# A change to a kernel

A Trainium2 kernel in raw Bass. Each change is traced through the code before it is run; then its result is given, and at the end why.

## The inputs

From the reference program:

~~~python
kernel_name = 'mk_seq_postln_d2_jaxref_r4_2f2ebc'
~~~

The reference program's inputs, by name, type and shape:

~~~text
L0_attn_x: float32 [8, 512, 256]
L0_attn_past_kv: float32 [16, 16, 16]
L0_attn_W_qkv: float32 [256, 768]
L0_attn_gn_weight: float32 [16]
L0_attn_gn_bias: float32 [16]
L0_ffn_W_fc: float32 [1024, 256]
L0_ffn_ln_w: float32 [1024]
L0_ffn_ln_b: float32 [1024]
L0_ffn_W_proj: float32 [256, 1024]
L1_attn_Wq: float32 [256, 256]
L1_attn_Wk: float32 [256, 256]
L1_attn_Wv: float32 [256, 256]
L1_attn_lambda_params: float32 [4]
L1_attn_g1: float32 [256]
L1_attn_g2: float32 [16]
L1_attn_g3: float32 [256]
L1_attn_W1: float32 [256, 256]
L1_attn_W2: float32 [256, 256]
L1_ffn_w_router: float32 [256, 8]
L1_ffn_wi: float32 [8, 256, 1024]
L1_ffn_wo: float32 [8, 1024, 256]
~~~

## The kernel

This version passes the check below. Parts that the changes do not touch are left out, as marked.

~~~python
from contextlib import ExitStack
import numpy as np
import concourse.bass as bass
from concourse import mybir
F32 = mybir.dt.float32
F32R = mybir.dt.float32r
BF16 = mybir.dt.bfloat16
I32 = mybir.dt.int32
U32 = mybir.dt.uint32
ALU = mybir.AluOpType
ACT = mybir.ActivationFunctionType
AX = mybir.AxisListType
P = 128
BATCH, SEQ, DIM = 8, 512, 256
TOKENS = BATCH * SEQ
TILES = TOKENS // P
TPB = SEQ // P
KD = DIM // P
HEADS, HD = 16, 16
HPK = P // HD
HID = 1024
NH = HID // P
LN_EPS = 1e-5
# ... lines 24 to 29 left out
GROUPS = UNIT // P
HALF = 64
RING = 3
RUN = 4
ROWS4 = DIM // RUN
EXPERTS, CAP, TOPK, MGROUPS = 8, 160, 2, 2
TPG = TILES // MGROUPS
# ... lines 37 to 43 stand in the diff
    gamma = 1.0 - 2.0 ** (-5.0 - np.arange(HEADS, dtype=np.float64))
    p = np.arange(P)
    parts = {}
# ... lines 47 to 61 left out
    parts["first"] = np.tile(EXPERTS - np.arange(EXPERTS), (P, 1))
    parts["firsthalf"] = (p % HD < HD // 2).astype(np.float64)[:, None]
    parts["sums"] = np.stack([(p // 32 % 2 == k) / (32.0 * HID) for k in range(2)], 1)
    parts["rmseps"] = np.full((P, 1), RMS_EPS)
# ... lines 66 to 72 stand in the diff
    at, where = 0, {}
    for name, a in parts.items():
        where[name] = (at, a.shape[1])
        at += a.shape[1]
    return np.concatenate([a for a in parts.values()], 1).astype(np.float32), where
LAYER0_CONSTS = ("block", "decay", "qdecay", "kdecay", "tiledecay", "even", "odd")
# ... lines 79 to 81 left out
class Signal:
    def __init__(self, net, ctx, name, head=0):
        self.sem = ctx.enter_context(net.nc.semaphore(name))
        self.head = head
        net.signals.append(self.sem)
        if head:
            net.nc.sync.sem_inc(self.sem, head)
    def after(self, count):
        return count + self.head
class Steps:
    def __init__(self, sem):
        self.sem, self.base, self.k = sem, 0, 0
    def done(self, more=0):
        self.k += more
        return self.base + self.k
    def enter(self, i, per):
        self.entry, self.per = self.base + self.k, per
        self.base, self.k = self.entry + i * per, 0
    def leave(self, times):
        assert self.k == self.per, (self.k, self.per)
        self.base, self.k = self.entry + times * self.per, 0
class Net:
    def __init__(self, nc, ctx, args):
        self.nc, self.args, self.ctx = nc, args, ctx
        self.sb = lambda name, shape, dt=F32: ctx.enter_context(nc.sbuf_tensor(name, shape, dt))
        self.passed = ctx.enter_context(nc.semaphore("passed"))
        self.passed_act = ctx.enter_context(nc.semaphore("passed_act"))
        self.passed_pool = ctx.enter_context(nc.semaphore("passed_pool"))
        self.x_res = self.sb("x_res", [P, TILES, DIM])
        self.w1T = self.sb("w1T", [P, KD, DIM])
        self.w2T = self.sb("w2T", [P, KD, DIM])
# ... lines 113 to 122 stand in the diff
        for name, (at, n) in WHERE.items():
# ... lines 124 to 140 left out
        self.signals = []
        self.par_in, self.g_in, self.wr_in = (Signal(self, ctx, n) for n in ("par_in", "g_in", "wr_in"))
        self.signals = []
# ... lines 144 to 146 left out
def retention(net, ctx):
    nc, a = net.nc, net.args
    def sb(name, shape, dt=F32):
        return ctx.enter_context(nc.sbuf_tensor("r_" + name, shape, dt))
# ... lines 151 to 157 stand in the diff
    rT, yT, square = sb("rT", [P, KD, SEQ]), sb("yT", [P, KD, SEQ]), sb("square", [P, P])
    xin = [sb(f"xin{i}", [P, DIM]) for i in range(4)]
    two = range(2)
# ... lines 161 to 191 left out
    xT_ready = sig("xT_ready")
# ... lines 193 to 217 left out
    rstd_ready = sig("rstd_ready")
# ... lines 219 to 225 stand in the diff
        with sp.Fori(0, BATCH) as b:
            for t in range(TPB):
                sp.wait_ge(x_turned.sem, x_turned.after(b * TPB + (t + 1 - 4)))
                sp.wait_ge(x_kept.sem, x_kept.after(b * TPB + (t + 1 - 4)))
                sp.dma_start(xin[t][:, :], x_rows[bass.ds(b * TPB + t, 1), :, :].rearrange("a p d -> (a p) d"))\
                    .then_inc(x_in[t].sem, 16)
    @block.gpsimd
    def _(pool):
# ... lines 234 to 250 left out
        steps = Steps(pool_step.sem)
# ... lines 252 to 469 left out
        steps = Steps(dve_step.sem)
# ... lines 471 to 516 left out
        scale, shift, tmp = (gaff[:, j, :] for j in range(3))
# ... lines 518 to 539 left out
        def add_rows(b, t):
            i = b * TPB + t
            dve.wait_ge(back_made.sem, back_made.after(i + 1))
            dve.wait_ge(x_kept.sem, x_kept.after(i + 1))
            dve.tensor_tensor(y1[t][:, :], pB[t % 2], flat(i), ALU.add).then_inc(back_taken.sem, 1)
            dve.wait_ge(back_taken.sem, back_taken.after(i + 1))
            dve.bn_stats(bst[:, t, :], y1[t][:, :]).then_inc(steps.sem, 1)
            dve.wait_ge(steps.sem, steps.done(1))
            dve.sem_inc(net.passed, 1)
            dve.bn_aggr(mv[:, t, :], bst[:, t, :]).then_inc(mv_ready.sem, 1)
        def norm_rows(b, t):
            i = b * TPB + t
            dve.wait_ge(rstd_ready.sem, rstd_ready.after(i + 1))
            dve.tensor_scalar(flat(i), y1[t][:, :], mv[:, t, 0:1], rstd[:, t:t + 1], ALU.subtract, ALU.mult)
# ... lines 554 to 585 left out
def rstd_of(pool, steps, out, var, eps, net, scale=1.0):
    pool.sem_inc(net.passed_pool, 1)
    pool.tensor_scalar(out, var, scale, eps, ALU.mult, ALU.add).then_inc(steps.sem, 1)
    pool.wait_ge(steps.sem, steps.done(1))
    return pool.tensor_tensor(out, out, net.table["minushalf"][:, 0:out.shape[1]], ALU.pow)
def batches(eng, body, steps=None, per=0):
# ... lines 592 to 602 left out
class Phase:
    def __init__(self, net, ctx, prefix):
        self.net, self.ctx, self.prefix = net, ctx, prefix
    def sb(self, name, shape, dt=F32):
        return self.ctx.enter_context(self.net.nc.sbuf_tensor(f"{self.prefix}_{name}", shape, dt))
# ... lines 608 to 614 stand in the diff
    raw_fc = ph.sb("raw_fc", [P, NH, DIM])
    raw_pj = ph.sb("raw_pj", [P, KD, HID])
# ... lines 617 to 628 left out
    sums, total, quant, turned, taken, step = (ph.sig(n) for n in ("sums", "total", "quant", "turned", "taken", "step"))
# ... lines 630 to 632 left out
        banks.append(([(sq[n], m, k) for k in range(KD) for m in range(KD)], dst))
# ... lines 634 to 647 left out
    block = ctx.enter_context(nc.Block())
# ... lines 649 to 666 left out
        for dst, src in ((net.gnw, "L0_attn_gn_weight"), (net.gnb, "L0_attn_gn_bias")):
# ... lines 668 to 679 left out
    def _(act):
        for n in range(SQUARES):
            dst = banks[n][1]
            act.wait_ge(turned.sem, turned.after(n + 1))
            nc.scalar.activation(dst, shaped(bank_of(n), dst), ACT.Copy).then_inc(taken_act.sem, 1)
    @block.vector
    def _(dve):
        steps = Steps(step.sem)
# ... lines 688 to 701 left out
        for j, raw in enumerate((raw_fc, raw_pj)):
# ... lines 703 to 727 left out
        for n, (blocks, _) in enumerate(banks):
# ... lines 729 to 746 left out
def ternary_ffn(net, ctx):
    nc = net.nc
    ph = Phase(net, ctx, "f")
    two, four = range(2), range(4)
# ... lines 751 to 754 left out
# ... lines 755 to 761 stand in the diff
    pS = ph.ps("pS", [P, SEQ])
    pB = pS[:, 0:TPB * 2].rearrange("p (t s) -> p t s", s=2)
    turned, xh_ready, xl_ready = (ph.sig(n) for n in ("turned", "xh_ready", "xl_ready"))
    up_made, gelued, high, split, squared = ph.sig("up_made"), ph.sig("gelued", 2), ph.sig("high"), ph.sig("split", NH), ph.sig("squared")
    down_made, y_taken = ph.sig("down_made", 4), ph.sig("y_taken", 2 * TPB)
    summed, sums_kept, sums_made, sums_taken = ph.sig("summed", 2), ph.sig("sums_kept"), ph.sig("sums_made"), ph.sig("sums_taken")
# ... lines 768 to 783 stand in the diff
# ... lines 784 to 786 left out
            mm.then_inc(turned.sem, 1)
# ... lines 788 to 876 left out
    def _(pool):
        steps = Steps(pool_step.sem)
        def inner(b):
            pool.wait_ge(var_ready.sem, var_ready.after(b + 1))
            rstd_of(pool, steps, rs[:, :], var[:, :], LN_EPS, net).then_inc(rs_ready.sem, 1)
        def outer(b):
            pool.wait_ge(rows_ready.sem, rows_ready.after(b + 1))
            rstd_of(pool, steps, yrs[:, :], ymv[:, :, 1], LN_EPS, net).then_inc(yrs_ready.sem, 1)
            pool.wait_ge(yrs_ready.sem, yrs_ready.after(b + 1))
            mean_square = net.q_rs[:, b * TPB:(b + 1) * TPB]
            pool.tensor_tensor(mean_square, yrs[:, :], yrs[:, :], ALU.mult).then_inc(steps.sem, 1)
            pool.wait_ge(steps.sem, steps.done(1))
            pool.tensor_tensor(mean_square, mean_square, ymv[:, :, 1], ALU.mult).then_inc(steps.sem, 1)
            pool.wait_ge(steps.sem, steps.done(1))
            rstd_of(pool, steps, mean_square, mean_square, RMS_EPS, net).then_inc(q_rs_ready.sem, 1)
        for b in range(BATCH):
            inner(b)
            outer(b)
# ... lines 895 to 901 stand in the diff
        def low_part(b, c):
            n = NH * b + c
            dve.wait_ge(high.sem, high.after(n + 1))
# ... lines 905 to 941 left out
        def norm(b):
            dve.wait_ge(yrs_ready.sem, yrs_ready.after(b + 1))
            for t in range(TPB):
                ins = dve.tensor_scalar(net.x_res[:, b * TPB + t, :], y[:, t, :], ymv[:, t, 0:1], yrs[:, t:t + 1], ALU.subtract, ALU.mult)
            ins.then_inc(steps.sem, 1)
            dve.wait_ge(steps.sem, steps.done(1))
# ... lines 948 to 968 left out
def attention_inputs(net, ctx):
    nc, a = net.nc, net.args
    ph = Phase(net, ctx, "q")
    two = range(2)
    held = lambda name, shape, dt=F32: net.projections.enter_context(nc.sbuf_tensor(name, shape, dt))
    net.ring = [held(f"t_ring{i}", [P, GROUPS * HEADS // RUN, HALF * RUN]) for i in range(RING)]
    net.q = [held(f"t_q{i}", [P, HEADS, HALF]) for i in two]
    own, net.signals = net.signals, []
    net.ring_zeroed = Signal(net, net.projections, "ring_zeroed")
    net.ring_in = [Signal(net, net.projections, f"ring_in{i}") for i in range(RING)]
    net.q_in = [Signal(net, net.projections, f"q_in{i}") for i in two]
    net.signals = own
# ... lines 981 to 992 left out
# ... lines 993 to 1006 stand in the diff
        for b in range(BATCH):
            for n in range(3):
                sp.wait_ge(item_ready.sem, item_ready.after(ITEMS * b + KD * (n + 1)))
                if n == 0:
                    sp.dma_start(net.q_dram[:, b * SEQ:(b + 1) * SEQ].rearrange("(k p) t -> p k t", p=P), res_q).then_inc(stored[n].sem, 16)
# ... lines 1012 to 1087 left out
        steps = Steps(step.sem)
# ... lines 1089 to 1091 left out
        def norm(b, p):
            if not isinstance(b, int) or b >= 2:
                dve.wait_ge(turned.sem, turned.after(b - 1))
                dve.sem_inc(net.passed, 1)
            for t in range(TPB):
                ins = dve.tensor_scalar(xn[p][:, t, :], tile_of(net, b * TPB + t), net.q_rs[:, bass.ds(b * TPB + t, 1)], None, ALU.mult)
            ins.then_inc(xn_ready.sem, 1)
# ... lines 1099 to 1137 left out
        first = (m // 2 * GROUPS + j) * P + m % 2 * HALF
        src = net.q_dram.rearrange("(h e) t -> e h t", e=HD)[:, :, first:first + HALF]
        sp.dma_start(net.q[m % 2][j * HD:(j + 1) * HD, :, :], src).then_inc(net.q_in[m % 2].sem, 16)
def load_diagonal(net, sp, part, m, i):
    runs = HEADS // RUN
    for j in range(GROUPS):
        first = ((m // 2 * GROUPS + j) * P + m % 2 * HALF) * RUN
        src = net.kv_dram[part].rearrange("(a p) t -> p a t", p=HD)[:, :, first:first + HALF * RUN]
# ... lines 1146 to 1150 left out
def per_token_attention(net, ctx):
    nc, a = net.nc, net.args
    ph = Phase(net, ctx, "t")
    two = range(2)
# ... lines 1155 to 1171 left out
        ph.sig(n, 4) for n in ("a_made", "a_taken", "t_made", "t_taken", "o_made", "o_taken", "u_made", "u_taken"))
    w_made, w_squared, w_scaled, summed = (ph.sig(n, 2) for n in ("w_made", "w_squared", "w_scaled", "summed"))
# ... lines 1174 to 1180 stand in the diff
        for m in range(1, CHUNKS):
            if m >= 2:
                sp.wait_ge(a_made.sem, a_made.after(SETS * (m - 1)))
                load_queries(net, sp, m)
                sp.wait_ge(o_made.sem, o_made.after(SETS * (m - 1)))
                load_keys(net, sp, m)
            sp.wait_ge(a_made.sem, a_made.after(SETS * m))
            load_values(net, sp, m)
    @block.tensor
    def _(pe):
# ... lines 1191 to 1295 left out
        steps = Steps(step.sem)
# ... lines 1297 to 1372 left out
def attention_mlp_and_route(net, ctx):
    nc, a = net.nc, net.args
    ph = Phase(net, ctx, "m")
    net.wi = [net.sb(f"wi{i}", [P, KD, HID]) for i in range(2)]
    net.wo = [net.sb(f"wo{i}", [P, NH, DIM]) for i in range(2)]
    own, net.signals = net.signals, []
# ... lines 1379 to 1384 stand in the diff
    ac = ph.sb("ac", [P, TPB, DIM])
# ... lines 1386 to 1390 left out
    yst, ymv, yrs = ph.sb("yst", [P, TPB, 6]), ph.sb("ymv", [P, TPB, 2]), ph.sb("yrs", [P, TPB])
# ... lines 1392 to 1397 left out
    copied, turned, aT_ready = (ph.sig(n) for n in ("copied", "turned", "aT_ready"))
    h_made, gelued, y_made, y_taken = ph.sig("h_made"), ph.sig("gelued"), ph.sig("y_made", 2), ph.sig("y_taken", 2)
    s_ready, mv_ready, yrs_ready, xn_ready = (ph.sig(n) for n in ("s_ready", "mv_ready", "yrs_ready", "xn_ready"))
    z_turned, xT_ready, l_made, l_taken = ph.sig("z_turned", 2), ph.sig("xT_ready", 1), ph.sig("l_made", 1), ph.sig("l_taken", 1)
    step, pool_step = ph.sig("step"), ph.sig("pool_step")
    lg = net.lg
    pr, s8, tmp = ph.sb("pr", [P, TILES, EXPERTS]), ph.sb("s8", [P, TILES, EXPERTS]), ph.sb("tmp", [P, TILES, EXPERTS])
    m1 = ph.sb("m1", [P, TILES])
# ... lines 1406 to 1413 stand in the diff
    slots, sources = (route[:, at - KEPT:at - KEPT + n] for at, n in (WHERE["slots"], WHERE["sources"]))
# ... lines 1415 to 1420 stand in the diff
        body(0, False, True)
        with eng.Fori(1, GB) as b:
# ... lines 1423 to 1425 left out
            if steps:
# ... lines 1427 to 1444 stand in the diff
        def base(b):
            pool.wait_ge(y_taken.sem, y_taken.after(2 * b))
            pool.sem_inc(net.passed_pool, 1)
# ... lines 1448 to 1465 left out
    def _(pe):
# ... lines 1467 to 1509 left out
        def count(g, kept):
            pe.wait_ge(mask_ready.sem, mask_ready.after(g + 1))
            pe.wait_ge(l_taken.sem, l_taken.after(kept))
            chosen = mask[:, g, :, :, :].rearrange("p k t e -> p (k t) e")
            pe.matmul(pC, tri[:, :], chosen.rearrange("p n e -> p (n e)"), start=True, stop=False, skip_group_check=True)
            for n in range(PAIRS - 1):
                behind = PAIRS - 1 - n
# ... lines 1517 to 1519 left out
        def ids(g):
            if g == 0:
                pe.wait_ge(xT_ready.sem, xT_ready.after(2 * BATCH))
            pe.wait_ge(given_ready.sem, given_ready.after(g + 1))
            for n in range(PAIRS):
# ... lines 1525 to 1532 stand in the diff
                turn_x(b - 1, 0)
            if behind:
# ... lines 1535 to 1554 left out
    def _(act):
# ... lines 1556 to 1594 left out
        all_batches(act, body)
# ... lines 1596 to 1601 stand in the diff
        def rows(b):
# ... lines 1603 to 1616 left out
        def norm(b):
            dve.wait_ge(yrs_ready.sem, yrs_ready.after(b + 1))
            dve.wait_ge(z_turned.sem, z_turned.after(2 * b))
            for t in range(TPB):
                ins = dve.tensor_scalar(xn[:, t, :], y[:, t, :], ymv[:, t, 0:1], yrs[:, t:t + 1], ALU.subtract, ALU.mult)
            ins.then_inc(xn_ready.sem, 1)
            for t in range(TPB):
                ins = dve.tensor_scalar(tile_of(net, b * TPB + t), y[:, t, :], ymv[:, t, 0:1], yrs[:, t:t + 1], ALU.subtract, ALU.mult)
            ins.then_inc(x_kept.sem, 1)
            dve.wait_ge(x_kept.sem, x_kept.after(b + 1))
# ... lines 1627 to 1629 left out
        def choose(g):
# ... lines 1631 to 1646 left out
            for k in range(TOPK):
# ... lines 1648 to 1658 left out
                if k < TOPK - 1:
                    dve.scalar_tensor_tensor(out=prg, in0=chosen, scalar=-2.0, in1=prg, op0=ALU.mult, op1=ALU.add).then_inc(steps.sem, 1)
                    dve.wait_ge(steps.sem, steps.done(1))
            dve.sem_inc(mask_ready.sem, 1)
        def give(g):
# ... lines 1664 to 1670 stand in the diff
                .then_inc(p_taken.sem, 1)
            dve.wait_ge(p_taken.sem, p_taken.after(g + 1))
# ... lines 1673 to 1694 stand in the diff
            dve.wait_ge(steps.sem, steps.done(1))
            dve.tensor_copy(net.y_id[:, g, :], idf[:, 1, 0, :])
            dve.tensor_copy(net.y_id[mine, 2, :], idf[mine, 1, 1, :]).then_inc(steps.sem, 1)
# ... lines 1698 to 1707 left out
        for src, dst in ((net.table["tri"], tri), (net.table["ones"], ones)):
# ... lines 1709 to 1717 left out
# ... lines 1718 to 1723 stand in the diff
    sp.dma_start(net.wo[p][:, :, :], a["L1_ffn_wo"][bass.ds(e, 1), :, :].rearrange("a (k p) n -> p (a k) n", p=P)).then_inc(net.w_in[p].sem, 16)
def fetch_rows(net, pool, e, r):
    n = RTILES[r][1]
# ... lines 1727 to 1739 stand in the diff
    yo = [ph.sb(f"yo{i}", [P, 3, DIM]) for i in two]
# ... lines 1741 to 1750 stand in the diff
    def in_pairs(eng, body, steps=None, per=0):
        with eng.Fori(0, EXPERTS // 2 - 1) as i:
# ... lines 1753 to 1756 left out
            if steps:
# ... lines 1758 to 1770 stand in the diff
            if r == 1:
                pool.wait_ge(d_dve.sem, d_dve.after(e + 1))
# ... lines 1773 to 1793 stand in the diff
# ... lines 1794 to 1796 left out
            for k in range(KD):
                for r, (r0, n) in enumerate(RTILES):
                    mm = pe.transpose(pX[k][:, r0:r0 + n], xr[p][0:n, r, k * P:(k + 1) * P], net.table["ident"][0:n, 0:n])
            mm.then_inc(turned.sem, 1)
        def body(e, p, behind):
            pe.wait_ge(wi_split.sem, wi_split.after(e + 1))
            pe.wait_ge(x_split.sem, x_split.after(e + 1))
            for c in range(NH):
                if later(e, 1) or c >= 4:
                    pe.wait_ge(h_split.sem, h_split.after(NH * e + c - 3))
                terms = [(w, x, k) for w, x in ((wih, xh), (wih, xl), (wil, xh)) for k in range(KD)]
                for j, (w, x, k) in enumerate(terms):
                    mm = pe.matmul(pH[c % 4][:, :], w[:, k, c * P:(c + 1) * P], x[p][:, k, :], start=(j == 0), stop=(j == len(terms) - 1))
                mm.then_inc(h_made.sem, 1)
            if behind:
                front(e + 1, 1 - p)
            pe.wait_ge(wo_split.sem, wo_split.after(e + 1))
            pe.wait_ge(h_split.sem, h_split.after(NH * (e + 1)))
            for r, (c0, n) in enumerate(DTILES):
                if r == 2:
                    pe.wait_ge(d_act.sem, d_act.after(2 * e + 1))
                elif later(e, 1):
                    if r == 0:
                        pe.wait_ge(d_act.sem, d_act.after(2 * e))
                    else:
                        pe.wait_ge(d_dve.sem, d_dve.after(e))
                terms = [(h, w, c) for h, w in ((hh, woh), (hh, wol), (hl, woh)) for c in range(NH)]
                for j, (h, w, c) in enumerate(terms):
                    mm = pe.matmul(pD[r % 2][0:n, :], h[:, c, c0:c0 + n], w[:, c, :], start=(j == 0), stop=(j == len(terms) - 1))
                mm.then_inc(d_made.sem, 1)
        front(0, 0)
        in_pairs(pe, body)
    @block.scalar
    def _(act):
        def wi_part(e, p):
            act.wait_ge(w_in[p].sem, w_in[p].after(16 * (e - p) + 32))
            if later(e, 1):
                act.wait_ge(h_made.sem, h_made.after(NH * e))
            nc.scalar.activation(wih[:, :, :], wi[p][:, :, :], ACT.Copy).then_inc(wi_high.sem, 1)
        def wo_part(e, p):
            if later(e, 1):
                act.wait_ge(d_made.sem, d_made.after(3 * e))
            nc.scalar.activation(woh[:, :, :], wo[p][:, :, :], ACT.Copy).then_inc(wo_high.sem, 1)
        def body(e, p, behind):
            if later(e, 1):
                act.wait_ge(d_made.sem, d_made.after(3 * e))
            for c in range(NH):
                act.wait_ge(h_made.sem, h_made.after(NH * e + c + 1))
# ... lines 1845 to 1859 stand in the diff
        def wi_part(e, p):
            dve.wait_ge(wi_high.sem, wi_high.after(e + 1))
            dve.tensor_tensor(wil[:, :, :], wi[p][:, :, :], wih[:, :, :], ALU.subtract).then_inc(wi_split.sem, 1)
        def wo_part(e, p):
            dve.wait_ge(wo_high.sem, wo_high.after(e + 1))
            dve.tensor_tensor(wol[:, :, :], wo[p][:, :, :], woh[:, :, :], ALU.subtract).then_inc(wo_split.sem, 1)
        def front(e, p):
            dve.wait_ge(turned.sem, turned.after(e + 1))
            for k in range(KD):
                ins = dve.tensor_copy(xh[p][:, k, :], pX[k][:, :])
            ins.then_inc(step.sem, 1)
            dve.wait_ge(step.sem, step.after(e + 1))
# ... lines 1872 to 1874 left out
        def body(e, p, behind):
            for c in range(NH):
                dve.wait_ge(h_high.sem, h_high.after(NH * e + c + 1))
                dve.scalar_tensor_tensor(out=hl[:, c, :], in0=pH[c % 4][:, :], scalar=0.0, in1=hh[:, c, :],
                                         op0=ALU.max, op1=ALU.subtract).then_inc(h_split.sem, 1)
                if c == 3 and later(e, 1):
                    wo_part(e, p)
# ... lines 1882 to 1981 stand in the diff
            with ExitStack() as ctx:
                done = ctx.enter_context(nc.semaphore("shown"))
                block = ctx.enter_context(nc.Block())
                src = net.att_res if shown == "att" else net.x_res
                @block.sync
                def _(sp):
                    sp.dma_start(out.rearrange("b (t p) d -> p (b t) d", p=P), src[:, :, :]).then_inc(done, 16)
                    sp.wait_ge(done, 16)
# ... lines 1990 to 2003 left out
~~~

## The check

Each version is built for the chip and then run in the instruction-level simulator with its race detector on. The run must end, and the outputs must be finite and agree with the reference within bounds. A version can fail by a data race, a semaphore race, a deadlock, NaN or inf, wrong values, a read of memory that it has not written, or a refusal by the build. The simulator fills memory that was never written with NaN and refuses most reads of bytes that still belong to an earlier tile.

## Change 1, to the kernel above

~~~diff
--- before.py
+++ after.py
@@ -37,7 +37,8 @@
 ROWS = MGROUPS * CAP
 SLOTS = EXPERTS * ROWS
 RTILES = [(0, 128), (128, 128), (256, 64)]
-NOWHERE = TOPK * TOKENS
+NOWHERE = TOKENS
+WORDS = 6
 SPARE = CAP - P
 PAIRS = TOPK * TPG
 def constant_table(names, of_them):
@@ -66,7 +67,7 @@
     parts["minushalf"] = np.full((P, HEADS), -0.5)
     parts["slots"] = np.tile(np.arange(CAP) + 1, (P, 1))
     group, k, t = np.meshgrid(np.arange(MGROUPS), np.arange(TOPK), np.arange(TPG), indexing="ij")
-    of_tile = np.stack([0 * t, (group * TPG + t) * P, k * TOKENS - NOWHERE], -1)
+    of_tile = np.stack([0 * t, (group * TPG + t) * P, 0 * t - NOWHERE], -1)
     of_row = np.array([1, 0, 0])
     parts["sources"] = of_tile.reshape(1, -1) + p[:, None] * np.tile(of_row, TOPK * MGROUPS * TPG)[None, :]
     parts = {name: a for name, a in parts.items() if (name in names) == of_them}
@@ -113,10 +114,11 @@
         self.q_dram = nc.dram_tensor("q_dram", [DIM, TOKENS], F32).ap()
         self.kv_dram = nc.dram_tensor("kv_dram", [2, ROWS4, TOKENS * RUN], F32).ap()
         self.x_dram = nc.dram_tensor("x_dram", [TOKENS, DIM], F32).ap()
-        self.y_dram = nc.dram_tensor("y_dram", [TOPK * TOKENS, DIM], F32).ap()
+        self.sum_dram = nc.dram_tensor("sum_dram", [TOKENS, DIM], F32).ap()
         self.att_res = self.sb("att_res", [P, TILES, DIM])
         self.lg = self.sb("lg", [P, TILES, EXPERTS])
         self.gates = self.sb("gates", [P, TOPK, TILES])
+        self.slot_gate = self.sb("slot_gate", [P, 3, EXPERTS])
         self.x_id, self.y_id = self.sb("x_id", [P, 3, EXPERTS], U32), self.sb("y_id", [P, 3, EXPERTS], U32)
         self.const = self.sb("const", [P, KEPT])
         self.table = {}
@@ -151,7 +153,7 @@
     def ps(name, shape):
         return ctx.enter_context(nc.psum_tensor("r_" + name, shape, F32))
     def sig(name, head=0):
-        return Signal(net, ctx, "r_" + name, head)
+        return Signal(net, net.short, "r_" + name, head)
     w, pkv_raw, w_in = net.w, net.pkv_raw, net.w0_in
     pkv = sb("pkv", [P, KD, P])
     gnw, gnb, gn_in = net.gnw, net.gnb, net.gn_in
@@ -219,7 +221,6 @@
     pool_step = sig("pool_step")
     dve_step = sig("dve_step")
     x_rows = a["L0_attn_x"].rearrange("b (t p) d -> (b t) p d", p=P)
-    nc.all_engine_barrier()
     block = ctx.enter_context(nc.Block())
     @block.sync
     def _(sp):
@@ -608,7 +609,7 @@
     def ps(self, name, shape):
         return self.ctx.enter_context(self.net.nc.psum_tensor(f"{self.prefix}_{name}", shape, F32))
     def sig(self, name, head=0):
-        return Signal(self.net, self.ctx, f"{self.prefix}_{name}", head)
+        return Signal(self.net, self.net.short, f"{self.prefix}_{name}", head)
 def prepare(net, ctx):
     nc, a = net.nc, net.args
     ph = Phase(net, ctx, "w")
@@ -755,7 +756,6 @@
     y, xb = ph.sb("y", [P, TPB, DIM]), ph.sb("xb", [P, TPB, DIM])
     both, var, rs, shift = ph.sb("both", [P, TPB, 2]), ph.sb("var", [P, TPB]), ph.sb("rs", [P, TPB]), ph.sb("shift", [P, TPB])
     yst, ymv, yrs = ph.sb("yst", [P, TPB, 6]), ph.sb("ymv", [P, TPB, 2]), ph.sb("yrs", [P, TPB])
-    zero_row, zero_ready, zeroed = ph.sb("zero_row", [P, DIM]), ph.sig("zero_ready"), ph.sig("zeroed")
     pX = ph.ps("pX", [P, SEQ])
     pH = [ph.ps(f"pH{i}", [P, SEQ]) for i in two]
     pY = [[ph.ps(f"pY{i}{h}", [P, 2, DIM]) for h in two] for i in two]
@@ -768,16 +768,7 @@
     var_ready, rs_ready, rows_ready, yrs_ready = (ph.sig(n) for n in ("var_ready", "rs_ready", "rows_ready", "yrs_ready"))
     q_rs_ready = ph.sig("q_rs_ready", 1)
     step, pool_step = ph.sig("step"), ph.sig("pool_step")
-    nc.all_engine_barrier()
     block = ctx.enter_context(nc.Block())
-    @block.sync
-    def _(sp):
-        sp.wait_ge(zero_ready.sem, zero_ready.after(1))
-        y_rows = net.y_dram.rearrange("(q a p) d -> q p a d", p=P, q=4)
-        for q in range(4):
-            sp.dma_start(y_rows[q], zero_row[:, :].rearrange("p (a d) -> p a d", a=1).broadcast_to([P, TOPK * TILES // 4, DIM]))\
-                .then_inc(zeroed.sem, 16)
-        sp.wait_ge(zeroed.sem, zeroed.after(64))
     @block.tensor
     def _(pe):
         def turn(b, k):
@@ -895,7 +886,6 @@
     @block.vector
     def _(dve):
         steps = Steps(step.sem)
-        dve.memset(zero_row[:, :], 0.0).then_inc(zero_ready.sem, 1)
         def low(b, k):
             dve.wait_ge(xh_ready.sem, xh_ready.after(2 * b + k + 1))
             dve.tensor_tensor(xl[b % 2][:, k, :], pX[:, :], xh[b % 2][:, k, :], ALU.subtract).then_inc(xl_ready.sem, 1)
@@ -993,14 +983,13 @@
     pE = [ph.ps(f"pE{i}", [P, SEQ]) for i in range(4)]
     pV = [ph.ps(f"pV{i}", [P, SEQ]) for i in two]
     lam_ready, exp_lam = (ph.sig(n) for n in ("lam_ready", "exp_lam"))
-    xn_ready, turned, xT_ready = (ph.sig(n, 1) for n in ("xn_ready", "turned", "xT_ready"))
+    xn_ready, turned, xT_ready = (ph.sig(n) for n in ("xn_ready", "turned", "xT_ready"))
     e_made, e_taken, v_made = ph.sig("e_made"), ph.sig("e_taken", 4), ph.sig("v_made")
     item_ready = ph.sig("item_ready", 6)
     stored = [ph.sig(f"stored{n}", 16) for n in range(3)]
     step, nothing_ready = ph.sig("step"), ph.sig("nothing_ready")
     nothing = ph.sb("nothing", [P, 1])
     ITEMS = 3 * KD
-    nc.all_engine_barrier()
     block = ctx.enter_context(nc.Block())
     @block.sync
     def _(sp):
@@ -1174,7 +1163,6 @@
     root_ready, scaled, es_ready, er_ready, done = (ph.sig(n) for n in ("root_ready", "scaled", "es_ready", "er_ready", "done"))
     row_squared, step = ph.sig("row_squared"), ph.sig("step")
     att = net.att_res
-    nc.all_engine_barrier()
     block = ctx.enter_context(nc.Block())
     @block.sync
     def _(sp):
@@ -1379,6 +1367,10 @@
     net.w_in = [Signal(net, net.ctx, f"w_in{i}") for i in range(2)]
     net.xr = [net.sb(f"xr{i}", [P, 3, DIM]) for i in range(2)]
     net.x_in = [Signal(net, net.ctx, f"x_in{i}") for i in range(2)]
+    net.wih, net.wil = (net.sb(n, [P, KD, HID], F32R) for n in ("wih", "wil"))
+    net.woh, net.wol = (net.sb(n, [P, NH, DIM], F32R) for n in ("woh", "wol"))
+    net.wi_high, net.wi_split, net.wo_high, net.wo_split = (
+        Signal(net, net.ctx, n) for n in ("wi_high", "wi_split", "wo_high", "wo_split"))
     net.signals = own
     two = range(2)
     wr = net.wr
@@ -1406,8 +1398,9 @@
     big = [P, MGROUPS, TOPK, TPG, EXPERTS]
     mask, pos = ph.sb("mask", big, BF16), ph.sb("pos", [P, PAIRS, EXPERTS])
     posk = ph.sb("posk", [P, MGROUPS, PAIRS])
-    hot = [ph.sb(f"hot{g}", [P, PAIRS, CAP], BF16) for g in two]
-    given = ph.sb("given", [P, MGROUPS, PAIRS, 3, EXPERTS], BF16)
+    hot = ph.sb("hot", [P, PAIRS, CAP], BF16)
+    given = ph.sb("given", [P, MGROUPS, PAIRS, WORDS, EXPERTS], BF16)
+    gate_parts, gate_rest = ph.sb("gate_parts", [P, 3, PAIRS], BF16), ph.sb("gate_rest", [P, PAIRS])
     tri, ones = ph.sb("tri", [P, P], BF16), ph.sb("ones", [P, P], BF16)
     idf = ph.sb("idf", [P, 2, 2, EXPERTS])
     route, route_in = ph.sb("route", [P, CONSTS.shape[1] - KEPT]), ph.sig("route_in")
@@ -1415,6 +1408,7 @@
     pI = [pZ, pX[:, 0, :]]
     shifted, exped, mask_ready, p_made, p_taken = (ph.sig(n) for n in ("shifted", "exped", "mask_ready", "p_made", "p_taken"))
     given_ready, hot_ready, ids_made, x_id_ready = (ph.sig(n) for n in ("given_ready", "hot_ready", "ids_made", "x_id_ready"))
+    sum_out = ph.sig("sum_out")
     x_kept, x_out, tables_ready = ph.sig("x_kept"), ph.sig("x_out"), ph.sig("tables_ready")
     GB = BATCH // MGROUPS
     def all_batches(eng, body, steps=None, per=0):
@@ -1427,18 +1421,19 @@
                 steps.leave(GB - 1)
         for b in range(GB, BATCH):
             body(b, True, b < BATCH - 1)
-    nc.all_engine_barrier()
-    block = ctx.enter_context(nc.Block())
+    block = ctx.enter_context(nc.Block(no_gpsimd_drain=True))
     @block.sync
     def _(sp):
         for e in range(2):
             load_expert(net, sp, e, e)
         sp.dma_start(route[:, :], a["consts"][:, KEPT:]).then_inc(route_in.sem, 16)
-        x_rows = net.x_dram.rearrange("(b t p) d -> b p t d", p=P, t=TPB)
+        x_rows, sum_rows = (d.rearrange("(b t p) d -> b p t d", p=P, t=TPB) for d in (net.x_dram, net.sum_dram))
         for b in range(BATCH):
             sp.wait_ge(x_kept.sem, x_kept.after(b + 1))
             sp.dma_start(x_rows[b], net.x_res[:, b * TPB:(b + 1) * TPB, :]).then_inc(x_out.sem, 16)
+            sp.dma_start(sum_rows[b], net.x_res[:, b * TPB:(b + 1) * TPB, :]).then_inc(sum_out.sem, 16)
         sp.wait_ge(x_out.sem, x_out.after(16 * BATCH))
+        sp.wait_ge(sum_out.sem, sum_out.after(16 * BATCH))
     @block.gpsimd
     def _(pool):
         steps = Steps(pool_step.sem)
@@ -1525,8 +1520,8 @@
                 if n % 8 == 0:
                     pe.wait_ge(hot_ready.sem, hot_ready.after(4 * g + n // 8 + 1))
                 what = given[:, g, n, :, :].rearrange("p v e -> p (v e)")
-                pe.matmul(pI[g][:, 0:24], hot[g][:, n, 0:P], what, start=(n == 0), stop=(n == PAIRS - 1), skip_group_check=True)
-                mm = pe.matmul(pI[g][:, 24:48], hot[g][:, n, SPARE:CAP], what, start=False, stop=(n == PAIRS - 1), skip_group_check=True)
+                pe.matmul(pI[g][:, 0:WORDS * EXPERTS], hot[:, n, 0:P], what, start=(n == 0), stop=(n == PAIRS - 1), skip_group_check=True)
+                mm = pe.matmul(pI[g][:, WORDS * EXPERTS:2 * WORDS * EXPERTS], hot[:, n, SPARE:CAP], what, start=False, stop=(n == PAIRS - 1), skip_group_check=True)
             mm.then_inc(ids_made.sem, 1)
         def body(b, before, behind):
             if before:
@@ -1596,6 +1591,9 @@
         take_x(BATCH - 1, 0)
         take_x(BATCH - 1, 1)
         exp(1)
+        act.wait_ge(net.w_in[0].sem, net.w_in[0].after(32))
+        nc.scalar.activation(net.wih[:, :, :], net.wi[0][:, :, :], ACT.Copy).then_inc(net.wi_high.sem, 1)
+        nc.scalar.activation(net.woh[:, :, :], net.wo[0][:, :, :], ACT.Copy).then_inc(net.wo_high.sem, 1)
     @block.vector
     def _(dve):
         steps = Steps(step.sem)
@@ -1664,7 +1662,21 @@
             chosen = mask[:, g, :, :, :].rearrange("p k t (a e) -> p (k t) a e", a=1).broadcast_to([P, PAIRS, 3, EXPERTS])
             what = sources[:, g * PAIRS * 3:(g + 1) * PAIRS * 3].rearrange("p (n v a) -> p n v a", v=3, a=1)
             dve.wait_ge(mask_ready.sem, mask_ready.after(g + 1))
-            dve.tensor_tensor(given[:, g, :, :, :], chosen, what.broadcast_to([P, PAIRS, 3, EXPERTS]), ALU.mult).then_inc(given_ready.sem, 1)
+            dve.tensor_tensor(given[:, g, :, 0:3, :], chosen, what.broadcast_to([P, PAIRS, 3, EXPERTS]), ALU.mult)
+            gate = net.gates[:, :, g * TPG:(g + 1) * TPG]
+            rest = gate_rest[:, :].rearrange("p (k t) -> p k t", k=TOPK)
+            parts = [gate_parts[:, i, :].rearrange("p (k t) -> p k t", k=TOPK) for i in range(3)]
+            dve.tensor_copy(parts[0], gate).then_inc(steps.sem, 1)
+            dve.wait_ge(steps.sem, steps.done(1))
+            dve.tensor_tensor(rest, gate, parts[0], ALU.subtract).then_inc(steps.sem, 1)
+            dve.wait_ge(steps.sem, steps.done(1))
+            dve.tensor_copy(parts[1], rest).then_inc(steps.sem, 1)
+            dve.wait_ge(steps.sem, steps.done(1))
+            dve.tensor_tensor(parts[2], rest, parts[1], ALU.subtract).then_inc(steps.sem, 1)
+            dve.wait_ge(steps.sem, steps.done(1))
+            each = gate_parts[:, :, :].rearrange("p v (n a) -> p n v a", a=1).broadcast_to([P, PAIRS, 3, EXPERTS])
+            dve.tensor_tensor(given[:, g, :, 3:6, :], chosen, each, ALU.mult).then_inc(given_ready.sem, 1)
+            dve.wait_ge(given_ready.sem, given_ready.after(g + 1))
         def place(g):
             dve.wait_ge(p_made.sem, p_made.after(g + 1))
             dve.tensor_tensor(pos[:, :, :].rearrange("p n e -> p (n e)"), pC, mask[:, g, :, :, :].rearrange("p k t e -> p (k t e)"), ALU.mult)\
@@ -1673,22 +1685,27 @@
             dve.tensor_reduce(posk[:, g, :], pos[:, :, :], AX.X, ALU.add).then_inc(steps.sem, 1)
             dve.wait_ge(steps.sem, steps.done(1))
         def one_hot(g):
+            if g:
+                dve.wait_ge(ids_made.sem, ids_made.after(g))
             numbers = slots.rearrange("p (a c) -> p a c", a=1).broadcast_to([P, 8, CAP])
             for q in range(4):
                 places = posk[:, g, 8 * q:8 * q + 8].rearrange("p (n a) -> p n a", a=1).broadcast_to([P, 8, CAP])
-                dve.tensor_tensor(hot[g][:, 8 * q:8 * q + 8, :], numbers, places, ALU.is_equal).then_inc(hot_ready.sem, 1)
+                dve.tensor_tensor(hot[:, 8 * q:8 * q + 8, :], numbers, places, ALU.is_equal).then_inc(hot_ready.sem, 1)
         def keep_ids(g):
             dve.wait_ge(ids_made.sem, ids_made.after(g + 1))
             last = slice(P - SPARE, P)
             mine = slice(g * SPARE, (g + 1) * SPARE)
-            each = [(pI[g][:, 24 * i:24 * i + 24].rearrange("p (v e) -> p e v", v=3), i) for i in two]
+            words = WORDS * EXPERTS
+            each = [(pI[g][:, words * i:words * (i + 1)].rearrange("p (v e) -> p e v", v=WORDS), i) for i in two]
             dve.tensor_reduce(idf[:, 0, 0, :], each[0][0][:, :, 0:2], AX.X, ALU.add)
             dve.tensor_reduce(idf[mine, 0, 1, :], each[1][0][last, :, 0:2], AX.X, ALU.add).then_inc(steps.sem, 1)
             dve.wait_ge(steps.sem, steps.done(1))
             dve.tensor_copy(net.x_id[:, g, :], idf[:, 0, 0, :])
             dve.tensor_copy(net.x_id[mine, 2, :], idf[mine, 0, 1, :]).then_inc(x_id_ready.sem, 1)
-            dve.tensor_reduce(idf[:, 1, 0, :], each[0][0], AX.X, ALU.add)
-            dve.tensor_reduce(idf[mine, 1, 1, :], each[1][0][last, :, :], AX.X, ALU.add).then_inc(steps.sem, 1)
+            dve.tensor_reduce(idf[:, 1, 0, :], each[0][0][:, :, 0:3], AX.X, ALU.add)
+            dve.tensor_reduce(idf[mine, 1, 1, :], each[1][0][last, :, 0:3], AX.X, ALU.add).then_inc(steps.sem, 1)
+            dve.tensor_reduce(net.slot_gate[:, g, :], each[0][0][:, :, 3:6], AX.X, ALU.add)
+            dve.tensor_reduce(net.slot_gate[mine, 2, :], each[1][0][last, :, 3:6], AX.X, ALU.add)
             dve.wait_ge(steps.sem, steps.done(1))
             dve.tensor_scalar(idf[:, 1, 0, :], idf[:, 1, 0, :], float(NOWHERE), None, ALU.add)
             dve.tensor_scalar(idf[mine, 1, 1, :], idf[mine, 1, 1, :], float(NOWHERE), None, ALU.add).then_inc(steps.sem, 1)
@@ -1718,6 +1735,10 @@
         place(1)
         one_hot(1)
         keep_ids(1)
+        dve.wait_ge(net.wi_high.sem, net.wi_high.after(1))
+        dve.tensor_tensor(net.wil[:, :, :], net.wi[0][:, :, :], net.wih[:, :, :], ALU.subtract).then_inc(net.wi_split.sem, 1)
+        dve.wait_ge(net.wo_high.sem, net.wo_high.after(1))
+        dve.tensor_tensor(net.wol[:, :, :], net.wo[0][:, :, :], net.woh[:, :, :], ALU.subtract).then_inc(net.wo_split.sem, 1)
 def load_expert(net, sp, e, p):
     a = net.args
     sp.dma_start(net.wi[p][:, :, :], a["L1_ffn_wi"][bass.ds(e, 1), :, :].rearrange("a (k p) n -> p (a k) n", p=P)).then_inc(net.w_in[p].sem, 16)
@@ -1727,13 +1748,12 @@
     pool.indirect_dma_start(net.xr[e % 2][0:n, r, :], None, net.x_dram[:, :],
                             bass.IndirectOffsetOnAxis(ap=net.x_id[0:n, r, e:e + 1], axis=0),
                             bounds_check=TOKENS - 1, oob_is_err=False).then_inc(net.x_in[e % 2].sem, 16)
-def experts(net, ctx):
+def experts_and_sum(net, ctx):
     nc = net.nc
     ph = Phase(net, ctx, "e")
     two = range(2)
     wi, wo, w_in = net.wi, net.wo, net.w_in
-    wih, wil = (ph.sb(n, [P, KD, HID], F32R) for n in ("wih", "wil"))
-    woh, wol = (ph.sb(n, [P, NH, DIM], F32R) for n in ("woh", "wol"))
+    wih, wil, woh, wol = net.wih, net.wil, net.woh, net.wol
     xr, x_in = net.xr, net.x_in
     xh, xl = ([ph.sb(f"{n}{i}", [P, KD, ROWS], F32R) for i in two] for n in ("xh", "xl"))
     hh, hl = (ph.sb(n, [P, NH, ROWS], F32R) for n in ("hh", "hl"))
@@ -1741,10 +1761,19 @@
     pX = [ph.ps(f"pX{k}", [P, ROWS]) for k in range(KD)]
     pH = [ph.ps(f"pH{i}", [P, ROWS]) for i in range(4)]
     pD = [ph.ps(f"pD{i}", [P, DIM]) for i in two]
+    stats, mean_var, root = ph.sb("stats", [P, TILES, 6]), ph.sb("mean_var", [P, TILES, 2]), ph.sb("root", [P, TILES])
+    sum_in = [ph.sig(f"sum_in{b}") for b in range(BATCH)]
+    mean_var_ready, root_ready, normed, out_stored, pool_step, dve_step = (
+        ph.sig(n) for n in ("mean_var_ready", "root_ready", "normed", "out_stored", "pool_step", "dve_step"))
+    sum_rows = net.sum_dram.rearrange("(b t p) d -> b p t d", p=P, t=TPB)
+    out_rows = net.out.rearrange("b (t p) d -> b p t d", p=P)
+    def of(b):
+        return slice(b * TPB, (b + 1) * TPB)
     stored, yo_free = [ph.sig(f"stored{i}") for i in two], ph.sig("yo_free", 2)
     turned, x_split, h_made, h_high, h_split, d_made, d_act, d_dve = (
         ph.sig(n, 3) for n in ("turned", "x_split", "h_made", "h_high", "h_split", "d_made", "d_act", "d_dve"))
-    wi_high, wi_split, wo_high, wo_split, step = (ph.sig(n) for n in ("wi_high", "wi_split", "wo_high", "wo_split", "step"))
+    wi_high, wi_split, wo_high, wo_split = net.wi_high, net.wi_split, net.wo_high, net.wo_split
+    step = ph.sig("step")
     DTILES = RTILES
     def later(i, n):
         return not isinstance(i, int) or i >= n
@@ -1758,13 +1787,20 @@
                 steps.leave(EXPERTS // 2 - 1)
         body(EXPERTS - 2, 0, True)
         body(EXPERTS - 1, 1, False)
-    nc.all_engine_barrier()
     block = ctx.enter_context(nc.Block())
     @block.sync
     def _(sp):
         for e in range(2, EXPERTS):
             sp.wait_ge(d_made.sem, d_made.after(3 * (e - 1)))
             load_expert(net, sp, e, e % 2)
+        for p in two:
+            sp.wait_ge(stored[p].sem, stored[p].after(48 * EXPERTS // 2))
+        for b in range(BATCH):
+            sp.dma_start(net.x_res[:, of(b), :], sum_rows[b]).then_inc(sum_in[b].sem, 16)
+        for b in range(BATCH):
+            sp.wait_ge(normed.sem, normed.after(b + 1))
+            sp.dma_start(out_rows[b], net.att_res[:, of(b), :]).then_inc(out_stored.sem, 16)
+        sp.wait_ge(out_stored.sem, out_stored.after(16 * BATCH))
     @block.gpsimd
     def _(pool):
         def send_rows(e, r):
@@ -1773,21 +1809,24 @@
             else:
                 pool.wait_ge(d_act.sem, d_act.after(2 * e + 1 + r // 2))
             n = RTILES[r][1]
-            pool.indirect_dma_start(net.y_dram[:, :], bass.IndirectOffsetOnAxis(ap=net.y_id[0:n, r, e:e + 1], axis=0),
-                                    yo[e % 2][0:n, r, :], None, bounds_check=TOPK * TOKENS - 1, oob_is_err=False)\
+            pool.indirect_dma_start(net.sum_dram[:, :], bass.IndirectOffsetOnAxis(ap=net.y_id[0:n, r, e:e + 1], axis=0),
+                                    yo[e % 2][0:n, r, :], None, bounds_check=TOKENS - 1, oob_is_err=False,
+                                    compute_op=ALU.add)\
                 .then_inc(stored[e % 2].sem, 16)
         for e in range(EXPERTS):
             if e + 2 < EXPERTS:
                 pool.wait_ge(turned.sem, turned.after(e + 1))
                 for r in range(3):
                     fetch_rows(net, pool, e + 2, r)
-            if e >= 2:
-                pool.wait_ge(stored[e % 2].sem, stored[e % 2].after(48 * (e // 2)))
+            if e:
+                pool.wait_ge(stored[1 - e % 2].sem, stored[1 - e % 2].after(48 * ((e + 1) // 2)))
                 pool.sem_inc(yo_free.sem, 1)
             for r in range(3):
                 send_rows(e, r)
-        for p in two:
-            pool.wait_ge(stored[p].sem, stored[p].after(48 * EXPERTS // 2))
+        steps = Steps(pool_step.sem)
+        for b in range(BATCH):
+            pool.wait_ge(mean_var_ready.sem, mean_var_ready.after(b + 1))
+            rstd_of(pool, steps, root[:, of(b)], mean_var[:, of(b), 1], LN_EPS, net).then_inc(root_ready.sem, 1)
     @block.tensor
     def _(pe):
         def front(e, p):
@@ -1845,15 +1884,13 @@
                 nc.scalar.activation(hh[:, c, :], pH[c % 4][:, :], ACT.Relu).then_inc(h_high.sem, 1)
             if behind:
                 wi_part(e + 1, 1 - p)
-            act.wait_ge(yo_free.sem, yo_free.after(e + 1 - 2))
+            act.wait_ge(yo_free.sem, yo_free.after(e - 1))
             for r in (0, 2):
                 n = DTILES[r][1]
                 act.wait_ge(d_made.sem, d_made.after(3 * e + r + 1))
-                nc.scalar.activation(yo[p][0:n, r, :], pD[0][0:n, :], ACT.Copy).then_inc(d_act.sem, 1)
+                nc.scalar.activation(yo[p][0:n, r, :], pD[0][0:n, :], ACT.Copy, scale=net.slot_gate[0:n, r, bass.ds(e, 1)]).then_inc(d_act.sem, 1)
             if behind:
                 wo_part(e + 1, 1 - p)
-        wi_part(0, 0)
-        wo_part(0, 0)
         in_pairs(act, body)
     @block.vector
     def _(dve):
@@ -1882,100 +1919,59 @@
             if behind:
                 front(e + 1, 1 - p)
                 wi_part(e + 1, 1 - p)
-            dve.wait_ge(yo_free.sem, yo_free.after(e + 1 - 2))
+            dve.wait_ge(yo_free.sem, yo_free.after(e - 1))
             dve.wait_ge(d_made.sem, d_made.after(3 * e + 2))
-            dve.tensor_copy(yo[p][:, 1, :], pD[1][:, :]).then_inc(d_dve.sem, 1)
-        wi_part(0, 0)
-        wo_part(0, 0)
+            dve.tensor_scalar(yo[p][:, 1, :], pD[1][:, :], net.slot_gate[:, 1, bass.ds(e, 1)], None, ALU.mult).then_inc(d_dve.sem, 1)
         front(0, 0)
         in_pairs(dve, body)
-def combine(net, ctx):
-    nc = net.nc
-    ph = Phase(net, ctx, "c")
-    AHEAD = 3
-    ya = [ph.sb(f"ya{i}", [P, TOPK, TPB, DIM]) for i in range(AHEAD)]
-    y, yo = ([ph.sb(f"{n}{i}", [P, TPB, DIM]) for i in range(2)] for n in ("y", "yo"))
-    yst, ymv, yrs = ([ph.sb(f"{n}{i}", [P, TPB, w]) for i in range(2)] for n, w in (("yst", 6), ("ymv", 2), ("yrs", 1)))
-    y_in = [ph.sig(f"y_in{i}") for i in range(AHEAD)]
-    stored = [ph.sig(f"stored{i}") for i in range(2)]
-    ya_used, ymv_ready, yrs_ready, normed, step, pool_step = (
-        ph.sig(n) for n in ("ya_used", "ymv_ready", "yrs_ready", "normed", "step", "pool_step"))
-    out_rows = net.out.rearrange("b (t p) d -> b p t d", p=P)
-    y_rows = net.y_dram.rearrange("(k b t p) d -> k b p t d", k=TOPK, b=BATCH, p=P)
-    nc.all_engine_barrier()
-    block = ctx.enter_context(nc.Block())
-    @block.gpsimd
-    def _(pool):
-        steps = Steps(pool_step.sem)
-        for b in range(BATCH):
-            pool.wait_ge(ymv_ready.sem, ymv_ready.after(b + 1))
-            rstd_of(pool, steps, yrs[b % 2][:, :, 0], ymv[b % 2][:, :, 1], LN_EPS, net).then_inc(yrs_ready.sem, 1)
-    @block.vector
-    def _(dve):
-        steps = Steps(step.sem)
-        def add_rows(b):
-            dve.wait_ge(y_in[b % AHEAD].sem, y_in[b % AHEAD].after(32 * (b // AHEAD + 1)))
-            if b >= 2:
-                dve.wait_ge(normed.sem, normed.after(b - 1))
-            for k in range(TOPK):
-                for t in range(TPB):
-                    i = b * TPB + t
-                    src = y[b % 2][:, t, :] if k else net.x_res[:, i, :]
-                    ins = dve.scalar_tensor_tensor(out=y[b % 2][:, t, :], in0=ya[b % AHEAD][:, k, t, :], scalar=net.gates[:, k, i:i + 1],
-                                                   in1=src, op0=ALU.mult, op1=ALU.add)
-                ins.then_inc(steps.sem, 1)
-                dve.wait_ge(steps.sem, steps.done(1))
-            dve.sem_inc(ya_used.sem, 1)
-            for t in range(TPB):
-                ins = dve.bn_stats(yst[b % 2][:, t, :], y[b % 2][:, t, :])
+        steps = Steps(dve_step.sem)
+        def measure(b):
+            dve.wait_ge(sum_in[b].sem, sum_in[b].after(16))
+            for t in range(b * TPB, (b + 1) * TPB):
+                ins = dve.bn_stats(stats[:, t, :], net.x_res[:, t, :])
             ins.then_inc(steps.sem, 1)
             dve.wait_ge(steps.sem, steps.done(1))
-            for t in range(TPB):
-                ins = dve.bn_aggr(ymv[b % 2][:, t, :], yst[b % 2][:, t, :])
-            ins.then_inc(ymv_ready.sem, 1)
-        def norm_rows(b):
-            dve.wait_ge(yrs_ready.sem, yrs_ready.after(b + 1))
-            if b >= 2:
-                dve.wait_ge(stored[b % 2].sem, stored[b % 2].after(16 * (b // 2)))
-            for t in range(TPB):
-                ins = dve.tensor_scalar(yo[b % 2][:, t, :], y[b % 2][:, t, :], ymv[b % 2][:, t, 0:1], yrs[b % 2][:, t, :], ALU.subtract, ALU.mult)
+            for t in range(b * TPB, (b + 1) * TPB):
+                ins = dve.bn_aggr(mean_var[:, t, :], stats[:, t, :])
+            ins.then_inc(mean_var_ready.sem, 1)
+        def norm(b):
+            dve.wait_ge(root_ready.sem, root_ready.after(b + 1))
+            for t in range(b * TPB, (b + 1) * TPB):
+                ins = dve.tensor_scalar(net.att_res[:, t, :], net.x_res[:, t, :], mean_var[:, t, 0:1], root[:, t:t + 1], ALU.subtract, ALU.mult)
             ins.then_inc(normed.sem, 1)
         for b in range(BATCH):
-            add_rows(b)
+            measure(b)
             if b:
-                norm_rows(b - 1)
-        norm_rows(BATCH - 1)
-    @block.sync
-    def _(sp):
-        def fetch(b):
-            for k in range(TOPK):
-                sp.dma_start(ya[b % AHEAD][:, k, :, :], y_rows[k, b]).then_inc(y_in[b % AHEAD].sem, 16)
-        for b in range(AHEAD):
-            fetch(b)
-        for b in range(BATCH):
-            if b + AHEAD < BATCH:
-                sp.wait_ge(ya_used.sem, ya_used.after(b + 1))
-                fetch(b + AHEAD)
-            sp.wait_ge(normed.sem, normed.after(b + 1))
-            sp.dma_start(out_rows[b], yo[b % 2][:, :, :]).then_inc(stored[b % 2].sem, 16)
-        for st in stored:
-            sp.wait_ge(st.sem, st.after(16 * BATCH // 2))
-PHASES = [prepare, retention, ternary_ffn, attention_inputs, per_token_attention, attention_mlp_and_route, experts, combine]
+                norm(b - 1)
+        norm(BATCH - 1)
+PHASES = [prepare, retention, ternary_ffn, attention_inputs, per_token_attention, attention_mlp_and_route, experts_and_sum]
 FINAL = True
+def neighbours(numbers):
+    runs = []
+    for n in sorted(numbers):
+        if runs and runs[-1][1] == n:
+            runs[-1][1] = n + 1
+        else:
+            runs.append([n, n + 1])
+    return runs
 def program(nc, args, out, phases=len(PHASES), shown=False):
     with ExitStack() as whole:
         net = Net(nc, whole, args)
         net.out = out
+        before = ExitStack()
         for phase in PHASES[:phases]:
-            net.signals = []
+            net.signals, net.short = [], ExitStack()
             with ExitStack() as ctx:
                 phase(net, ctx)
             if phase is ternary_ffn:
                 net.layer0.close()
             if phase is per_token_attention:
                 net.projections.close()
-            for sem in net.signals:
-                nc.sync.sem_clear(sem)
+            before.close()
+            before = net.short
+            for first, behind in neighbours(sem.num for sem in net.signals):
+                nc.sync.sem_clear(range(first, behind))
+        before.close()
         net.layer0.close()
         net.projections.close()
         if shown:
~~~

### Trace

1. Hunks in order.
 - Constants: NOWHERE 8192 to 4096, WORDS = 6; third `sources` word becomes -NOWHERE.
 - Net: `y_dram` out, `sum_dram` [4096, 256] in; `slot_gate` [P,3,8] added.
 - `sig` moves to `net.short`; `all_engine_barrier` removed from `retention` and the phases after it.
 - ternary_ffn: zero fill of `y_dram` removed.
 - attention_inputs: heads of xn_ready, turned, xT_ready 1 to 0.
 - mlp phase: wih/wil/woh/wol and four signals made persistent; one `hot`; `given` with 6 words; gate parts; `sum_out` store; `no_gpsimd_drain=True`; early expert 0 split.
 - experts: accumulating scatter, gate scaling, final norm; combine removed.
 - program: range clears, short stacks closed one phase later.

2. Index arithmetic. Word 0 is p (0..127), word 1 is tile*128 (at most 31*128 = 3968), word 2 is -4096; all are exact in BF16. A filled slot gives p + tile*128 - 4096 + 4096 = token. An empty slot gives 0 + 4096, above `bounds_check=TOKENS - 1`, so it is dropped. `x_id` sums only 0:2, so an empty slot gathers row 0, a written row.

3. Do duplicate rows meet in one accumulating DMA? The Trainium skill's DMA page says a repeated destination keeps one addend only. For one expert a token has at most one slot, since the second choice follows `scalar=-2.0` on the chosen one. The three row tiles of an expert carry group 0 slots 0..127, group 1 slots 0..127, and slots 128..159 of both: column SPARE+q with q = 96..127 is slot 128..159, taken through `last`. No row appears twice.

4. Do two experts' accumulates overlap? The same page warns that an accumulate beside another access of the bytes loses data. Before sending e, pool waits `stored[1 - e % 2].after(48 * ((e + 1) // 2))`: e=1 waits stored[0] >= 48; e=2 stored[1] >= 48; e=5 stored[0] >= 144; e=7 stored[0] >= 192. Each is the full count of all sends of that parity through e-1. The initial `sum_rows[b]` stores are waited by sp at 128 before the mlp block ends. The reload of x_res follows `stored[p].after(192)` for both parities. Ordered at both ends.

5. yo_free: head 2, increments at pool e = 1..7. ACT at e waits e-1+2 = e+1: e=0 needs 1, e=1 needs 2, both from the head; e=2 needs 3, pool's e=1 step, after sends of expert 0 landed; e=7 needs 8, pool's e=6 step, after expert 5. yo[p] is therefore free of the send of e-2. Pool's e-1 step does not depend on ACT's e, so no cycle.

6. Gate words. `parts[0]` is written, waited; `rest = gate - parts[0]` waited; `parts[1]` waited; `parts[2]` waited; then the product with `given_ready`. The first three words are an earlier DVE instruction before the one that signals. Three BF16 parts carry about 24 bits, and each slot has one nonzero term, so the sum restores the gate. Reuse of gate_parts by g=1 follows `given_ready.after(g + 1)`. The writes of `net.gates` in choose stand in left-out lines and are not judged; the printed wait is on `mask_ready`, raised at choose's end. Operand shapes are [P,32,3,8] on both sides.

7. PSUM of ids. Columns 0:48 and 48:96 of one bank, 384 bytes. The first matmul has start=True and clears the bank's bits; the second at n=0 finds clear bits and overwrites, later ones add, as the PSUM page states. Does PE reuse pZ while the added slot_gate reductions read it? ids(0) waits `xT_ready.after(2 * BATCH)`, so all batch transposes precede; g=1 uses pX. Nothing printed after ids rewrites them in the phase.

8. Single `hot`. one_hot(1) waits `ids_made.after(1)`, raised on the last matmul of ids(0); matmuls complete in order. ids(0) needs one_hot(0), give(0), and the batches, all before one_hot(1) in DVE order. hot_ready runs to 4, then 8; ids(1) waits 5..8. No circular wait appears.

9. slot_gate. The two reductions carry no increment. Rows: tile 0 from g=0, tile 1 from g=1, tile 2 partitions 0..31 and 32..63 through `mine`. ACT reads 0:128 of tile 0 and 0:64 of tile 2; DVE reads tile 1; all written. Later DVE instructions in the same queue signal, among them wi_split and wo_split, and the block ends between writer and reader. Scale as a [P,1] operand is what the ScalarE page allows; the DVE form is a pointer scalar.

10. Early split. ACT waits `w_in[0].after(32)`, both loads of expert 0, then wi_high = 1, wo_high = 1; DVE gives wi_split = wo_split = 1. Experts' PE waits for 1 at e=0; at e=1 ACT waits h_made.after(8) before rewriting wih, and wi_split becomes 2. The removed calls `wi_part(0, 0)` and `wo_part(0, 0)` are replaced one for one. F32R outputs stay on ACT and DVE.

11. Semaphores without the barrier. Can a number be reused before its clear is ordered? Phase k's stack closes after phase k+1, so k+2 is the first to reuse it; sync's clear lies before k+1's block, whose end stands between. `neighbours` groups only numbers in net.signals, and the persistent ones made inside a phase are kept out through `own`. Can late heads be mistaken? A missing head only lowers a count, so no wait passes early. xn_ready was the visible danger: DVE runs norm for b=0 and 1 without a wait, so two increments could meet value 2 without the head; with head 0 that is gone. For `turned`, norm at b=2 waits 1, guarded by b >= 2. Other heads have producers that follow waits; left-out lines limit this check.

12. no_gpsimd_drain. Pool's last work is fetches into persistent xr, counted on persistent x_in and read by PE in the next phase; yrs_ready is consumed by DVE. Nothing short-lived remains outstanding in the printed lines.

13. Final norm. sum_in[b] has its own semaphore, 16; bn_stats wait, bn_aggr raises mean_var_ready, pool makes four roots per batch, norm writes att_res, normed b+1 releases the store, and 128 is waited. att_res's earlier readers belong to the finished phase. The interleave measure(b), norm(b-1) has no cycle.

14. Space. mlp gains 32768 bytes of split weights, 3072 of given, 320 of gate parts, 96 of slot_gate, and loses 10240 of hot; the total cannot be formed because declarations are left out. The named persistent tensors come to roughly 140 KiB, leaving considerable room of 208.

15. Nothing certain fails. The riskiest new access is the read-modify-write of sum_dram, closed by the wait on `stored[1 - e % 2]`. The remaining doubt is the race detector's view of sync's heads, and the unseen gates writes and space total. The forecast is a pass.

Verdict before the run: it passes the check (chance of passing: 77 in 100).

### Result

The version passed the check. It also gave the right result on a Trainium2 chip.

## Why change 1 passed

A near version failed with a semaphore race:

~~~text
SemaphoreRace: DVE (I-4733) increments semaphore 188:q_xn_ready from 2 to 3 and is not ordered after PE (I-4545)'s wait for it >= 2, which can be met by SP (I-4262) (incremented it to 1) and also by this update: on hardware the wait may pass after either.
~~~

From that version to this one (the hunks that bear on the fault; 9 others are left out):

~~~diff
--- before.py
+++ after.py
@@ -984,5 +984,5 @@
     pV = [ph.ps(f"pV{i}", [P, SEQ]) for i in two]
     lam_ready, exp_lam = (ph.sig(n) for n in ("lam_ready", "exp_lam"))
-    xn_ready, turned, xT_ready = (ph.sig(n, 1) for n in ("xn_ready", "turned", "xT_ready"))
+    xn_ready, turned, xT_ready = (ph.sig(n) for n in ("xn_ready", "turned", "xT_ready"))
     e_made, e_taken, v_made = ph.sig("e_made"), ph.sig("e_taken", 4), ph.sig("v_made")
     item_ready = ph.sig("item_ready", 6)
~~~

The easiest break was the set of signal heads once `nc.all_engine_barrier()` was removed from attention_inputs. `Signal` raises a head with `net.nc.sync.sem_inc(self.sem, head)`, and nothing then ordered that SP increment before the other engines' work. DVE's `norm` waits on `turned` only from b = 2, so batches 0 and 1 raise `xn_ready` twice with no wait on `turned` between.

The near version had `ph.sig(n, 1)`. PE (I-4545) waited for >= 2, meant as the SP head (I-4262) plus DVE's first increment. With the head unordered, DVE's two increments could also make 2. The message names that pair: DVE (I-4733) is not ordered after the wait, which SP's increment or DVE's own can meet. The rule comes from the message.

`(ph.sig(n) for n in ("xn_ready", "turned", "xT_ready"))` removes SP from the count. The first wait now needs 1, which only DVE's first increment supplies, since DVE's increments come in order. In the kernel before change 1 the barrier protected the head.

On the chip, a value of 2 in the near version still implies at least one DVE increment, so stale data looks unlikely there; not run. The passing version also gave the right result on a chip.

The trace in hindsight. Step 11 decided it: it named `xn_ready`, saw that `norm` runs b = 0 and 1 without a wait, and found the danger of two increments meeting the value 2 gone with head 0. The near version's message confirms that reading. The counts recomputed agree: the 48, 144 and 192 for `stored`, e + 1 for `yo_free`, 384 bytes of PSUM, and 32768, 3072, 320, 96 and 10240 bytes of SBUF.

Steps 6, 11, 12 and 14 rested partly on left-out lines: the writes of `net.gates`, PE's waits in attention_inputs, Pool's fetches and the full space total. The pass settles the build's space and the race detector's view of the remaining heads for this version.

To carry over. When a barrier between phases is removed, check each semaphore whose head one engine adds: if nothing else orders the head and its producer's increments alone can reach the value of the first wait on it, the late head and the later increments become interchangeable.
